# A change to a kernel

A Trainium2 kernel in raw Bass. Each change is traced through the code before it is run; then its result is given, and at the end why.

## The inputs

From the reference program:

~~~python
kernel_name = 'mk_gnn_preln_d4_gnn_r32_426ea2'
~~~

The reference program's inputs, by name, type and shape:

~~~text
x: float32 [3125, 128]
src: int32 [50000]
dst: int32 [50000]
edge_attr_64: float32 [50000, 64]
L0_gnn_W: float32 [128, 128]
L0_gnn_b: float32 [128]
L0_gnn_gamma: float32 [128]
L0_gnn_beta: float32 [128]
L1_gnn_Wq: float32 [128, 128]
L1_gnn_bq: float32 [128]
L1_gnn_Wk: float32 [128, 128]
L1_gnn_bk: float32 [128]
L1_gnn_Wv: float32 [128, 128]
L1_gnn_bv: float32 [128]
L1_gnn_We: float32 [64, 128]
L1_gnn_Wskip: float32 [128, 128]
L1_gnn_bskip: float32 [128]
L1_gnn_g1: float32 [128]
L1_gnn_b1: float32 [128]
L1_gnn_g2: float32 [128]
L1_gnn_b2: float32 [128]
L1_gnn_Wf1: float32 [128, 512]
L1_gnn_bf1: float32 [512]
L1_gnn_Wf2: float32 [512, 128]
L1_gnn_bf2: float32 [128]
L2_gnn_fc1_w: float32 [384, 128]
L2_gnn_attn_l1: float32 [3, 128]
L2_gnn_attn_r1: float32 [3, 128]
L2_gnn_res1_w: float32 [384, 128]
L2_gnn_bias1: float32 [3, 128]
L2_gnn_fc2_w: float32 [128, 384]
L2_gnn_attn_l2: float32 [1, 128]
L2_gnn_attn_r2: float32 [1, 128]
L2_gnn_res2_w: float32 [128, 384]
L2_gnn_bias2: float32 [1, 128]
L3_gnn_Wl0: float32 [128, 128]
L3_gnn_Wr0: float32 [128, 128]
L3_gnn_b0: float32 [128]
L3_gnn_g0: float32 [128]
L3_gnn_be0: float32 [128]
L3_gnn_rm0: float32 [128]
L3_gnn_rv0: float32 [128]
L3_gnn_Wl1: float32 [128, 128]
L3_gnn_Wr1: float32 [128, 128]
L3_gnn_b1: float32 [128]
L3_gnn_g1: float32 [128]
L3_gnn_be1: float32 [128]
L3_gnn_rm1: float32 [128]
L3_gnn_rv1: float32 [128]
~~~

## The kernel

This version passes the check below. Parts that the changes do not touch are left out, as marked.

~~~python
from contextlib import ExitStack
import concourse.bass as bass
import numpy as np
from concourse import mybir
F32 = mybir.dt.float32
BF16 = mybir.dt.bfloat16
I32 = mybir.dt.int32
ALU = mybir.AluOpType
ACT = mybir.ActivationFunctionType
AX_X = mybir.AxisListType.X
P = 128
N, E, D, ED = 3125, 50000, 128, 64
NT = -(-N // P)
NP = NT * P
TURN = 4
FIRST = NT % TURN
TURNS = [(0, FIRST)] + [(t, t + TURN) for t in range(FIRST, NT, TURN)]
NJ = len(TURNS)
GC = 4
NG = -(-E // (P * GC))
CH = NG * GC
EP = CH * P
QA = 4
CQ = CH // QA
H1, C1 = 8, 16
H2 = 3
FF = 4 * D
BIG = 1.0e30
EPS = 1e-5
BANK = 512
UNROLL = 4
WEIGHTED = {"attn": (H1, C1, 0.25), "gat1": (H2, D, 1.0), "gat2": (1, D, 1.0)}
PASSES = tuple(WEIGHTED)
DG = 4
NGRP = -(-N // DG)
STEPS = CH + NGRP - 2
HALF = NGRP // 2
KEYS = NT * DG
BATCH = 8
NB = -(-STEPS // BATCH)
PER = P // BATCH
NC = -(-STEPS // P)
LAST = P // DG
UNITS = (NC - 1) * DG + 1
assert STEPS - (NC - 1) * P <= LAST and NB * BATCH - (NC - 1) * P <= LAST
SPAN = [(max(0, c * P - (CH - 2)), min(NGRP, (c + 1) * P)) for c in range(NC)]
SPAN_AT = [sum(b - a for a, b in SPAN[:c]) for c in range(NC + 1)]
ENDW = SPAN[NC - 1][1] - SPAN[NC - 1][0]
SEL_W = SPAN_AT[NC] + (DG - 1) * ENDW
HI = 5
NPR = NG // 2
PB = 2 * GC
RB = 8
AHEAD = 2
BEHIND = 7
PIECES = NT // HI
XW = 3 * D + 2
FULL = E // P
WIDE = 2 * BATCH
HTURNS = -(-CH // WIDE)
DEG_LATE = NC - 2
RING = 9
SAME0 = 20
# ... lines 64 to 70 stand in the diff
NPIECE = len(PIECE)
LANDED = [max(i for i, q in enumerate(PIECE) if q[0] == c) + 1 for c in range(NC)]
assert NG % 2 == 0 and CH % QA == 0 and CQ <= P
def width(name):
    return WEIGHTED[name][0] * (WEIGHTED[name][1] + 1)
class Count:
    def __init__(self, sem, passes, n):
        self.sem = sem
        self.base = {p: n * i for i, p in enumerate(passes)}
    def at(self, p, i, back=0):
        return self.base[p] + i - back + 1
class RingSignal:
    def __init__(self, sems, passes, dmas=1, n=NG):
        self.sems, self.ring, self.each = sems, len(sems), 16 * dmas
        self.base, self.total = {}, [0] * len(sems)
        for p in passes:
            self.base[p] = list(self.total)
            for g in range(n):
                self.total[g % self.ring] += self.each
    def of(self, r):
        return self.sems[r % self.ring]
    def at(self, p, g, before=0):
        return (g // self.ring + 1 - before) * self.each + self.base[p][g % self.ring]
class Steps:
    def __init__(self, names, base, turns=1):
        assert len(set(names)) == len(names), names
        self.base, self.n = base, len(names)
        self.index = {name: i for i, name in enumerate(names)}
        self.end = base + turns * self.n
    def at(self, name, turn=0):
        return self.base + self.index[name] + turn * self.n
def ticks(stages):
    for i in range(-2, NPR + 2):
        for what, per, off in stages:
            n = per * i + off
            if 0 <= n < (NG if per == 2 else NPR):
                what(n)
class Order:
    def __init__(self, sem):
        self.sem, self.n, self.place, self.seq = sem, 0, {}, {}
    def lay(self, stage, *names, apart=()):
        self.seq[stage] = []
        for i in range(NJ + max(lag for _, lag in names)):
            for name, lag in names:
                j = i - lag
                if 0 <= j < NJ:
                    self.n += name not in apart
                    self.place[stage, name, j] = self.n
                    self.seq[stage].append((name, j))
    def at(self, stage, name, j=NJ - 1):
        return self.place[stage, name, j]
def in_turns(order, stage, **steps):
    assert set(steps) == {name for name, _ in order.seq[stage]}, (stage, set(steps))
    for name, j in order.seq[stage]:
        steps[name](j)
def gnn_stack_kernel(nc, out, x, src, dst, edge_attr_64, **w):
    ctx = ExitStack()
    with ctx:
        def sb(name, shape, dt=F32):
            return ctx.enter_context(nc.sbuf_tensor(name, shape, dt))
        def sem(name):
            return ctx.enter_context(nc.semaphore(name))
        def hbm(name, shape, dt=F32):
            return nc.dram_tensor(name, shape, dt, kind="Internal").ap()
        esrc = hbm("esrc", [EP], I32)
        edst = hbm("edst", [P + EP], I32)
        attr_given = hbm("attr_given", [EP, ED])
        eattr = hbm("eattr", [EP, ED])
        breaks = hbm("breaks", [CH + 1, P + 2])
        same_hbm = hbm("same_hbm", [NG, P, GC * P], BF16)
        q_tab = hbm("q_tab", [NP, D])
        row_tab = {"attn": hbm("t_attn", [NP, 2 * D]), "gat1": hbm("t_gat1", [NP, D + H2]),
                   "gat2": hbm("t_gat2", [NP, D + 1])}
        adj_hbm = hbm("adj_hbm", [NC, P, KEYS * P], BF16)
        starts = {"attn": hbm("starts_q", [EP + NP, D]), "gat1": hbm("starts_er1", [EP + NP, H2]),
                  "gat2": hbm("starts_er2", [EP + NP, 2])}
        er_tab = {"gat1": hbm("er_gat1", [NP, H2]), "gat2": hbm("er_gat2", [NP, 2])}
        ends = {p: hbm(f"ends_{p}", [EP + P + CH, width(p)]) for p in PASSES}
        ident = sb("ident", [P, P])
        ones = sb("ones", [P, P])
# ... lines 151 to 222 left out
        arena = sb("arena", [P, 29476])
# ... lines 224 to 297 left out
        late = carve(arena, {"v_parts": (P, (3, UNITS, D), BF16), "v_rows": (P, (2, DG, D), F32),
# ... lines 299 to 336 left out
        s_small, s_src, s_ones = sem("s_small"), sem("s_src"), sem("s_ones")
# ... lines 338 to 358 left out
        keys_t = sem("keys_t")
        hot_done = sem("hot_done")
        built = sem("built")
        adj_done = sem("adj_done")
        adj_out = [sem(f"adj_out{i}") for i in range(2)]
        adj_in = [sem(f"adj_in{i}") for i in range(RING)]
        spmm_done = sem("spmm_done")
        v_done = sem("v_done")
# ... lines 367 to 404 left out
        pe_o, act_o, dve_o, pool_o = (Order(sem(f"node_{e}")) for e in ("pe", "act", "dve", "pool"))
        act_o.lay("n0", ("hi", 0), ("mid", 1))
        dve_o.lay("n0", ("r1", 0), ("r2", 1))
# ... lines 408 to 422 left out
        act_o.lay("gat2", ("sda", 0), ("mid", 1), ("apa", 0), ("hi", 0))
        dve_o.lay("gat2", ("den", 0), ("rec", 0), ("num", 0), ("yr", 0), ("xad", 0), ("bna", 0), ("aga", 0), ("r1", 1),
                  ("rsa", 0), ("nma", 0), ("r2", 1))
        pe_o.lay("sage1", ("tr", 0), ("la", 0), ("lh", 0))
        act_o.lay("sage1", ("hc", 0), ("sc", 0), ("mid", 2), ("hi", 1))
        dve_o.lay("sage1", ("yh", 0), ("ya", 0), ("yb", 0), ("hs", 0), ("r1", 1), ("r2", 2))
# ... lines 429 to 446 left out
        bits_c, s_bits = own_chain("s_bits", ["and", "lo", "hi", "brk", "brk2"])
# ... lines 448 to 472 left out
        def split_at(order, b):
            return [(step, j) for step, j in order.seq["n0"]
                    if SPLIT_AT[step] + 3 * j // 2 == b]
# ... lines 476 to 512 left out
        def _(sp):
# ... lines 514 to 578 left out
            def store_adj(ch):
                sp.wait_ge(adj_done, min(NB, (ch + 1) * PER))
# ... lines 581 to 594 left out
            for g in range(NG):
# ... lines 596 to 598 left out
                if kept < NC - 1 and g == groups_by((kept + 1) * PER + 3):
# ... lines 600 to 608 left out
            sp.wait_ge(spmm_done, UNITS)
# ... lines 610 to 697 left out
            def load_adj(i):
                for n, (ch, t0, t1) in enumerate(PIECE):
                    u, step = i * NPIECE + n, (DG * P if ch < NC - 1 else P)
                    if u >= RING:
                        sp.wait_ge(spmm_done, UNITS + u - RING + 1)
                    sp.dma_start(ring[:, u % RING, 0:(t1 - t0) * step], adj_hbm[ch, :, t0 * step:t1 * step])\
# ... lines 704 to 707 left out
            for j in range(NJ):
                t0, t1 = TURNS[j]
                sp.wait_ge(dve_o.sem, dve_o.at("sage2", "yx", j))
                whole = min(t1, N // P)
                load(out[t0 * P:whole * P, :].rearrange("(t p) n -> p t n", p=P), x_sb[:, t0:whole, :])
                if whole < t1:
# ... lines 714 to 716 left out
        def _(pool):
# ... lines 718 to 795 left out
            g.memset(xs0[:, :, 3 * D:XW], 1.0).then_inc(s_ones, 1)
# ... lines 797 to 880 left out
        def _(act):
# ... lines 882 to 930 left out
            def keys_copied(c0, c1, lo_bank, key_bank):
                for k, (tile, b) in enumerate(((lo_t, lo_bank), (key_t, key_bank))):
                    act.wait_ge(keys_ps, (1 if c0 == 0 else 3) + k)
                    copy(tile[:, c0:c1, :].rearrange("p c s -> p (c s)"), ps[:, b * BANK:b * BANK + (c1 - c0) * P])\
                        .then_inc(keys_t, 1)
            keys_copied(0, SOON, 0, 1)
            def hi(j):
# ... lines 938 to 943 left out
            def mid(j):
                act.wait_ge(dve_o.sem, dve_o.at("n0", "r1", j))
                copy(split_of(j, 1), tiles(hn, j)).then_inc(act_o.sem, 1)
            act.wait_ge(s_brk, BRKS)
            for b in range(NB):
                ch, at = b // PER, b % PER * BATCH
                act.wait_ge(built, b + 1)
                if b % PER == 0 and ch >= 2:
                    act.wait_ge(spmm_done, (ch - 1) * DG)
# ... lines 953 to 957 left out
                copy(o.rearrange("p k (s e) -> p k s e", s=2),
                     bank(b % 2 * 2, 2).rearrange("p (s c) -> p s c", s=2)[:, :, 0:BATCH // 2 * KEYS]
                     .rearrange("p s (e k) -> p k s e", k=KEYS)).then_inc(adj_done, 1)
                if b == LATE_AT:
                    keys_copied(SOON, NC, 4, 6)
                for step, j in split_at(act_o, b):
                    (hi if step == "hi" else mid)(j)
                if b == NB // 2:
# ... lines 966 to 968 left out
            def pick(i):
                for dl in range(DG):
                    act.wait_ge(picked, i * 2 * DG + dl + 1)
                    copy(agg_t[:, dl:HALF * DG:DG], bank(dl)[:, 0:HALF]).then_inc(agg_done, 1)
            def split_rows(i):
                for ch in range(NC):
                    act.wait_ge(v_done, UNITS + i * NC + ch + 1)
# ... lines 976 to 1056 left out
            def deviation(stage, k, after):
                def step(j):
                    t0, t1 = TURNS[j]
                    act.wait_ge(dve_o.sem, dve_o.at(stage, after, j))
                    a.activation(sd[:, k, t0:t1], mv[:, k, t0:t1, 1], ACT.Sqrt, bias=eps_c[:, :]).then_inc(act_o.sem, 1)
# ... lines 1062 to 1129 left out
                                         bias=b1c[:, 0 if sign > 0 else 1, h:h + 1])
                    i.then_inc(act_o.sem, 1)
                return step
            def ex(j):
                act.wait_ge(act_o.sem, act_o.at("gat1", "neg", j))
                v = neg_b[:, j % 2, :, 0:count(j) * P]
                a.activation(v, v, ACT.Exp, scale=-1.0).then_inc(act_o.sem, 1)
            in_turns(act_o, "gat1", tc=heads_copy, neg=one_side(neg_b, -1.0), pos=one_side(pos_b, 1.0), ex=ex)
            edge_pass("gat2")
            def high(stage, after_eng, after):
                def step(j):
                    act.wait_ge(after_eng.sem, after_eng.at(stage, after, j))
                    copy(xs1[:, TURNS[j][0]:TURNS[j][1], 0, :], tiles(h_sb, j)).then_inc(act_o.sem, 1)
                return step
            def middle(stage):
                def step(j):
                    act.wait_ge(dve_o.sem, dve_o.at(stage, "r1", j))
                    copy(xs1[:, TURNS[j][0]:TURNS[j][1], 1, :], tiles(part2, j)).then_inc(act_o.sem, 1)
                return step
            in_turns(act_o, "gat2", sda=deviation("gat2", 0, "aga"), mid=middle("gat2"),
                     apa=normed("gat2", 0, "nma", x_sb, h_sb, ACT.Relu), hi=high("gat2", act_o, "apa"))
            def mean_in(stage):
                def step(j):
                    act.wait_ge(pe_o.sem, pe_o.at(stage, "la", j))
                    for k, t in enumerate(range(*TURNS[j])):
                        i = a.activation(h_sb[:, t, :], part(bank(6), k), ACT.Copy, scale=cnt_r[:, t:t + 1])
                    i.then_inc(act_o.sem, 1)
                return step
            for i, p in enumerate(("sage1", "sage2")):
                split_rows(i)
                pick(1 + i)
                hc = turned(p, "tr", lambda j: ht2[:, j % 2, 0:count(j) * P], lambda j: 4 + j % 2)
                if p == "sage1":
                    in_turns(act_o, p, hc=hc, sc=mean_in(p), mid=middle(p), hi=high(p, dve_o, "hs"))
                else:
                    in_turns(act_o, p, hc=hc, sc=mean_in(p))
        @block.tensor
        def _(pe):
            mm = nc.tensor.matmul
            c = chains["prep"]
            pe.wait_ge(s_steps, c.at("look_ps"))
            mm(ps[0:1, 0:1], falls[:, :], ones[0:CQ, 0:1], start=True, stop=True).then_inc(s_steps, 1)
            pe.wait_ge(s_steps, c.at("sort_pool"))
            unsorted_pe = pe.value_load(unsorted_i[0:1, 0:1], min_val=0, max_val=EP)
            with pe.If(unsorted_pe > 0):
                for step, mat in (("pre", upper), ("tot", ones)):
                    pe.wait_ge(s_sort, sort_c.at(step))
                    for n0 in range(0, NP, BANK):
                        n1 = min(n0 + BANK, NP)
                        i = mm(ps[:, n0:n1], mat[:, :], held[:, n0:n1], start=True, stop=True)
                    i.then_inc(s_sort, 1)
            pe.sem_inc(s_steps, 1)
            pe.wait_ge(s_steps, c.at("cols"))
            for a in range(QA):
                mm(ps[:, a * CQ:(a + 1) * CQ], src_rf[:, a, :], ident[0:CQ, 0:CQ], start=True, stop=True)
                i = mm(ps[:, BANK + a * CQ:BANK + (a + 1) * CQ], dst_rf[:, a, :], ident[0:CQ, 0:CQ], start=True, stop=True)
            i.then_inc(s_steps, 1)
            pe.wait_ge(s_steps, c.end)
            mm(ps[:, 2 * BANK:2 * BANK + CH], bc(ident[:, 0:1], [P, P]), dst_f[:, :], start=True, stop=True)\
                .then_inc(last_ps, 1)
            for a in range(QA):
                mm(ps[0:CQ, 6 * BANK + 400 + a:6 * BANK + 401 + a], dst_f[:, a * CQ:(a + 1) * CQ], ident[:, P - 1:P],
                   start=True, stop=True)
            mm(ps[0:H1, 6 * BANK:6 * BANK + CH], bc(ident[:, P - 1:P], [P, H1]), dst_f[:, :], start=True, stop=True)
            mm(ps[0:H1, 7 * BANK + 64:7 * BANK + 64 + CH], bc(ident[:, 0:1], [P, H1]), dst_f[:, :], start=True, stop=True)\
                .then_inc(s_bnd, 1)
            pe.wait_ge(step_cmp, 1)
            for turn in range(HTURNS):
                slot, n = turn % 2, min(WIDE, CH - turn * WIDE)
                pe.wait_ge(s_hot, turn + 1)
                for k in range(n):
                    i = mm(bank(7)[:, 0:NT], hot_lo[:, slot, :, k], hot_hi[:, slot, :, k],
                           start=turn == 0 and k == 0, stop=turn == HTURNS - 1 and k == n - 1, skip_group_check=True)
                i.then_inc(s_hist, 1)
            pe.wait_ge(step_keys, 1)
            def keys_of(c0, c1, lo_bank, key_bank):
                for tile, b in ((lo_s, lo_bank), (key_i, key_bank)):
                    for ch in range(c0, c1):
                        at = b * BANK + (ch - c0) * P
                        i = nc.tensor.transpose(ps[:, at:at + P], tile[:, ch, :].bitcast(F32) if tile is key_i else tile[:, ch, :],
# ... lines 1210 to 1227 stand in the diff
                if b >= 2:
                    pe.wait_ge(adj_done, b - 1)
                for e in range(BATCH):
                    at = (b % 2 * 2 + e // 4) * BANK + e % 4 * KEYS
                    i = mm(ps[:, at:at + KEYS], hot_e[:, b % 3, :, e], hot_k[:, b % 3, :, e], start=True, stop=True)
                i.then_inc(built, 1)
# ... lines 1234 to 1244 stand in the diff
                    if a0 < a1:
                        off = SPAN_AT[ch] - SPAN[ch][0]
                        g0 = half * HALF
                        i = mm(bank(2 + half)[0:DG, a0 - g0:a1 - g0], vdeg[:, ch, :], sel_b[:, off + a0:off + a1],
                               start=ch == DEG_FROM[half], stop=ch == DEG_TO[half], skip_group_check=True)
# ... lines 1250 to 1263 stand in the diff
            i.then_inc(s_in, 1)
            def in_degrees():
                pe.wait_ge(s_in, in_c.at("tiny"))
                for t in range(NT):
                    m = min(P, NGRP * DG - t * P)
                    i = mm(bank(7)[0:m, t:t + 1], by_dl[:, :, :].rearrange("d g e -> d (g e)")[:, t * P:t * P + m],
                           ones[0:DG, 0:1], start=True, stop=True)
                i.then_inc(s_in, 1)
            def in_sums():
                pe.wait_ge(s_in, in_c.at("cum_ps"))
                mm(bank(6)[:, 0:NT], upper[:, :], deg[:, 1, :], start=True, stop=True)
                mm(bank(6)[:, 32:32 + NT], ones[:, :], deg[:, 1, :], start=True, stop=True).then_inc(s_in, 1)
            def pick(i, p):
                pe.wait_ge(sel_done, i + 1)
                if i == 0:
                    pe.wait_ge(v_done, UNITS)
                else:
                    pe.wait_ge(v_done, UNITS + i * NC - 1)
                for half in range(2):
                    if i > 0:
                        low = [ch for ch in range(NC) if half == 1 or SPAN[ch][0] < HALF]
                        pe.wait_ge(v_low, (i - 1) * NC + low[-1] + 1)
                    for dl in range(DG):
                        if i == 0 and (half, dl) == (0, 2):
                            pe.wait_ge(s_in, in_c.at("tiny"))
                        if i == 0 and (half, dl) == (1, 0):
                            in_degrees()
                        if i == 0 and (half, dl) == (1, 1):
                            in_sums()
                        if i == 0 and (half, dl) == (1, 2):
                            pe.wait_ge(s_in, in_c.at("max"))
                        g0, g1 = half * HALF, (half + 1) * HALF
                        use = [ch for ch in range(NC) if SPAN[ch][0] < g1 and SPAN[ch][1] > g0]
                        for ch in use:
                            a0, a1 = max(SPAN[ch][0], g0), min(SPAN[ch][1], g1)
                            off = SPAN_AT[ch] - SPAN[ch][0]
                            if ch == NC - 1:
                                off += dl * ENDW
                            u = dl if ch < NC - 1 else 0
                            lhs = [v_early[:, ch, u, :]] if i == 0 else [v_parts[:, s, ch * DG + u, :] for s in range(3)]
                            for s, l in enumerate(lhs):
                                i_ = mm(bank(half * 4 + dl)[:, a0 - g0:a1 - g0], l, sel_of[p][:, off + a0:off + a1],
                                        start=ch == use[0] and s == 0, stop=ch == use[-1] and s == len(lhs) - 1,
                                        skip_group_check=True)
                        i_.then_inc(picked, 1)
                pe.wait_ge(agg_done, (i + 1) * 2 * DG)
            def stream(i):
                for n, (ch, t0, t1) in enumerate(PIECE):
                    u = i * NPIECE + n
                    pe.wait_ge(adj_in[u % RING], 16 * (u // RING + 1))
                    if ch == 0:
                        stage = "gat2" if i == 0 else "sage1"
                        pe.wait_ge(dve_o.sem, dve_o.at(stage, "r2", max(t1 - 1 - FIRST, -1) // TURN + 1))
                    if t0 == 0 and ch >= 2:
                        pe.wait_ge(v_done, UNITS + i * NC + ch - 1)
                    for t in range(t0, t1):
                        for dl in range(DG if ch < NC - 1 else 1):
                            at = ((t - t0) * DG + dl if ch < NC - 1 else t - t0) * P
                            m = mm(bank(ch % 2 * 4 + dl)[:, 0:3 * D], ring[:, u % RING, at:at + P],
                                   xs1[:, t, :, :].rearrange("p s c -> p (s c)"), start=t == 0, stop=t == NT - 1)
                    m.then_inc(spmm_done, 1)
            def edge_pass(p):
                W = width(p)
                heads, cols, _ = WEIGHTED[p]
                kh = PB * heads
                n_er = starts[p].shape[1]
                if p in er_all:
                    cs = chains["s_" + p]
                    pe.wait_ge(s_steps, cs.at("er_ps"))
                    for a in range(QA):
                        for h in range(n_er):
                            i = nc.tensor.transpose(ps[:, h * BANK + a * CQ:h * BANK + (a + 1) * CQ],
                                                    er_r[:, a, h:P * n_er:n_er], ident[0:CQ, 0:CQ])
                    i.then_inc(s_steps, 1)
                    pe.wait_ge(s_steps, cs.end)
                def attr_t(g):
                    pe.wait_ge(attr_in.of(g), attr_in.at(p, g))
                    if g >= 1:
                        pe.wait_ge(attr_sb_done.sem, attr_sb_done.at(p, g, 1))
                    for k in range(GC):
# ... lines 1344 to 1583 left out
        def _(dve):
# ... lines 1585 to 1705 left out
                def at(t):
                    return t[:, c0:c1, :]
# ... lines 1708 to 1737 left out
            def rest(j):
# ... lines 1739 to 1742 left out
                dve.wait_ge(act_o.sem, act_o.at("n0", "hi", j))
# ... lines 1744 to 1746 left out
            def lowest(j):
                dve.wait_ge(act_o.sem, act_o.at("n0", "mid", j))
# ... lines 1749 to 1765 left out
                last.then_inc(s_bn, 1)
            def spans(k):
                if k == 0:
                    dve.wait_ge(s_bnd, bnd_c.at("link"))
                    tt(span_m[:, 1, 1:CH], dst_fl[:, 0, 1:CH], dst_fl[:, 1, 0:CH - 1], ALU.is_equal)
                    tt(span_m[:, 0, :], dst_fl[:, 0, :], dst_fl[:, 1, :], ALU.is_equal).then_inc(s_bnd, 1)
                    dve.wait_ge(s_bnd, bnd_c.at("cont"))
                    tt(span_m[:, 0, :], span_m[:, 0, :], span_m[:, 1, :], ALU.mult).then_inc(s_bnd, 1)
                else:
                    dve.wait_ge(s_bnd, bnd_c.end)
                    ts(span_m[:, 2:4, :], span_m[:, 0:2, :], -1.0, BIG, ALU.add, ALU.mult)
                    v.tensor_copy(spread[:, :].rearrange("h (g c) -> h g c", c=C1),
                                  bc(ident[0:H1, 0:H1].rearrange("h (g c) -> h g c", c=1), [H1, H1, C1]))
                    for ch in range(NC):
                        i = ts(step_f[:, 1, ch:ch + 1], step_f[:, 2, ch:ch + 1], float(-SPAN[ch][0]), None, ALU.add)
                    i.then_inc(key_math, 1)
            in_loop = {b: [(rest if step == "r1" else lowest, j) for step, j in split_at(dve_o, b)] for b in range(NB)}
            for k, part_of in enumerate(key_steps(SOON, NC, key_late, step_keys)):
                in_loop[k].append((lambda part_of: part_of(), part_of))
            in_loop[SPANS_AT].append((spans, 0))
            in_loop[SPANS_AT + 1].append((spans, 1))
            in_loop[NB // 2 - 4].append((bn_step, "var"))
            for k, name in enumerate(("rs", "a", "b1", "b2", "b3")):
                in_loop[NB // 2 + 4 + 2 * k].append((bn_step, name))
            def hot_steps(b):
                if b >= 3:
                    dve.wait_ge(built, b - 2)
                at = b * BATCH
                lo = lo_t[:, at // P, at % P:at % P + BATCH]
                key = key_t[:, at // P, at % P:at % P + BATCH]
                tt(hot_e[:, b % 3, :, :], iota_rep[:, :, :], bc(lo.rearrange("p (a s) -> p a s", a=1), [P, P, BATCH]),
                   ALU.is_equal)
                tt(hot_k[:, b % 3, :, :], iota_rep[:, 0:KEYS, :],
                   bc(key.rearrange("p (a s) -> p a s", a=1), [P, KEYS, BATCH]), ALU.is_equal).then_inc(hot_done, 1)
            def same(g):
                r = g % UNROLL
                dve.wait_ge(dst_row_in.of(r), dst_row_in.at("gcn", g))
                if g >= UNROLL:
                    dve.wait_ge(same_out.of(r), same_out.at("gcn", g, 1))
                tt(same_b[:, r, :, :], dst_row[:, r, :, ::-1],
                   bc(dst_i[:, g * GC:(g + 1) * GC].rearrange("p (k c) -> p k c", c=1), [P, GC, P]), ALU.is_equal)\
                    .then_inc(same_done.sem, 1)
            def v_row(n):
                dve.wait_ge(spmm_done, n + 1)
                if n < UNITS - 1:
                    v.tensor_copy(vdeg[:, n // DG, n % DG:n % DG + 1], bank(4 + n % 4)[:, 3 * D:3 * D + 1])
                else:
                    for d in range(DG):
                        rows_d = slice(d * LAST, (d + 1) * LAST)
                        v.tensor_copy(vdeg[rows_d, NC - 1, d:d + 1], bank(4 + n % 4)[rows_d, 3 * D:3 * D + 1])
                v.reduce_sum(v_early[:, n // DG, n % DG, :],
                             bank(4 + n % 4)[:, 0:3 * D].rearrange("p (s c) -> p c s", s=3), axis=AX_X).then_inc(v_done, 1)
            def sel(p):
                v.memset(sel_of[p][:, SPAN_AT[NC - 1]:SEL_W], 0.0).then_inc(sel_zero, 1)
                for ch in range(NC):
                    g0, g1 = SPAN[ch]
                    if ch < NC - 1:
                        i = ts(sel_of[p][:, SPAN_AT[ch]:SPAN_AT[ch + 1]], grp_row[:, 0:g1 - g0], step_f[:, 1, ch:ch + 1],
                               None, ALU.is_equal)
                    else:
                        dve.wait_ge(sel_zero, 1 if p == "gcn" else 2)
                        for d in range(DG):
                            rows_d, at = slice(d * LAST, (d + 1) * LAST), SPAN_AT[ch] + d * ENDW
                            i = ts(sel_of[p][rows_d, at:at + ENDW], grp_row[rows_d, 0:ENDW], step_f[rows_d, 1, ch:ch + 1],
                                   None, ALU.is_equal)
                    if p == "gcn":
                        i = ts(sel_b[:, SPAN_AT[ch]:SPAN_AT[ch + 1]], grp_row[:, 0:g1 - g0], step_f[:, 1, ch:ch + 1], None,
                               ALU.is_equal)
                i.then_inc(sel_done, 1)
            def pick(i):
                for dl in range(DG):
                    dve.wait_ge(picked, i * 2 * DG + DG + dl + 1)
                    v.tensor_copy(agg_t[:, HALF * DG + dl:NGRP * DG:DG], bank(4 + dl)[:, 0:HALF]).then_inc(agg_done, 1)
            dve.wait_ge(keys_t, 2)
            done = 0
            for b in range(NB):
                if b == SOON * PER:
                    dve.wait_ge(keys_t, 4)
                hot_steps(b)
                for step, k in in_loop[b]:
# ... lines 1846 to 1852 stand in the diff
            dve.wait_ge(built, NB)
            sel("gcn")
            for k in range(done, UNITS):
                v_row(k)
            dve.wait_ge(adj_out[0], 16 * (NC // 2))
            dve.wait_ge(s_in, in_c.at("by_dl"))
            for half in range(2):
                i = tt(by_dl[:, half * HALF:(half + 1) * HALF, :],
                       bc(bank(2 + half)[0:DG, 0:HALF].rearrange("d (g e) -> d g e", e=1), [DG, HALF, DG]),
                       bc(ident[0:DG, 0:DG].rearrange("d (g e) -> d g e", g=1), [DG, HALF, DG]), ALU.mult)
            i.then_inc(s_in, 1)
            m = NGRP * DG - (NT - 1) * P
            dve.wait_ge(s_in, in_c.at("read"))
            v.tensor_copy(deg[:, 1, 0:NT - 1], bank(7)[:, 0:NT - 1])
            v.tensor_copy(deg[0:m, 1, NT - 1:NT], bank(7)[0:m, NT - 1:NT]).then_inc(s_in, 1)
            dve.wait_ge(s_in, in_c.at("tot"))
            v.tensor_copy(tot[:, :], bank(6)[:, 32:32 + NT]).then_inc(s_in, 1)
            v.tensor_copy(cum[:, :], bank(6)[:, 0:NT]).then_inc(s_in, 1)
            ts(norm[:, 1, :], deg[:, 1, :], 1.0, None, ALU.max).then_inc(s_in, 1)
            dve.wait_ge(s_in, in_c.at("scan"))
            v.tensor_tensor_scan(tot_x[:, :], ones[:, 0:NT], tot[:, :], 0.0, ALU.mult, ALU.add)
            v.reciprocal(cnt_r[:, :], norm[:, 1, :]).then_inc(s_in, 1)
            dve.wait_ge(s_in, in_c.at("ex"))
            tt(tot_x[:, :], tot_x[:, :], tot[:, :], ALU.subtract).then_inc(s_in, 1)
            dve.wait_ge(s_in, in_c.at("last"))
            tt(cum[:, :], tot_x[:, :], cum[:, :], ALU.add).then_inc(s_in, 1)
            dve.wait_ge(s_in, in_c.end)
            c = idx_c
            dve.wait_ge(s_idx, c.at("nz"))
            ts(n(0), deg[:, 1, :], 0.0, None, ALU.is_gt).then_inc(s_idx, 1)
            dve.wait_ge(s_idx, c.at("end"))
            stt(n(1), cum[:, :], -1.0, n(0), ALU.add, ALU.mult).then_inc(s_idx, 1)
            dve.wait_ge(s_idx, c.at("end_ii"))
            v.tensor_copy(ni(0), n(1)).then_inc(s_idx, 1)
            dve.wait_ge(s_idx, c.at("end_xor"))
            ts(ni(1), ni(0), P - 1, None, ALU.bitwise_xor).then_inc(s_idx, 1)
            dve.wait_ge(s_idx, c.at("end_f"))
            v.tensor_copy(n(2), ni(1)).then_inc(s_idx, 1)
            dve.wait_ge(s_idx, c.at("end_m"))
            stt(n(2), n(2), float(-EP), n(0), ALU.add, ALU.mult).then_inc(s_idx, 1)
            dve.wait_ge(s_idx, c.at("end_i"))
            ts(n(2), n(2), float(EP), None, ALU.add).then_inc(s_idx, 1)
            dve.wait_ge(s_idx, c.at("blk_i"))
            ts(ni(2), ni(0), 7, None, ALU.logical_shift_right).then_inc(s_idx, 1)
            dve.wait_ge(s_idx, c.at("blk_f"))
            v.tensor_copy(n(3), ni(2)).then_inc(s_idx, 1)
            dve.wait_ge(s_idx, c.at("start"))
            tt(n(4), cum[:, :], deg[:, 1, :], ALU.subtract).then_inc(s_idx, 1)
            dve.wait_ge(s_idx, c.at("inner"))
            stt(n(4), n(3), float(P), n(4), ALU.mult, ALU.is_ge).then_inc(s_idx, 1)
            dve.wait_ge(s_idx, c.at("blk_m"))
            tt(n(4), n(4), n(0), ALU.mult).then_inc(s_idx, 1)
            dve.wait_ge(s_idx, c.at("blk_n"))
            stt(n(3), n(3), float(EP + P), n(2), ALU.add, ALU.subtract).then_inc(s_idx, 1)
            dve.wait_ge(s_idx, c.at("gi_m"))
            tt(n(3), n(3), n(4), ALU.mult).then_inc(s_idx, 1)
            dve.wait_ge(s_idx, c.at("gi"))
            tt(end_i[:, :], n(3), n(2), ALU.add).then_inc(s_idx, 1)
            dve.wait_ge(s_idx, c.at("st_i"))
            tt(n(5), cum[:, :], deg[:, 1, :], ALU.subtract).then_inc(s_idx, 1)
            dve.wait_ge(s_idx, c.at("st_x"))
            v.tensor_copy(ni(3), n(5)).then_inc(s_idx, 1)
            dve.wait_ge(s_idx, c.at("st_f"))
            ts(ni(4), ni(3), P - 1, None, ALU.bitwise_xor).then_inc(s_idx, 1)
            dve.wait_ge(s_idx, c.at("id_f"))
            v.tensor_copy(n(6), node_i[:, :])
            v.tensor_copy(n(7), ni(4)).then_inc(s_idx, 1)
            dve.wait_ge(s_idx, c.at("st_d"))
            ts(n(6), n(6), float(EP), None, ALU.add).then_inc(s_idx, 1)
            dve.wait_ge(s_idx, c.at("st_m"))
            tt(n(7), n(7), n(6), ALU.subtract).then_inc(s_idx, 1)
            dve.wait_ge(s_idx, c.at("st_n"))
            tt(n(7), n(7), n(0), ALU.mult).then_inc(s_idx, 1)
            dve.wait_ge(s_idx, c.at("start_i"))
            tt(start_i[:, :], n(7), n(6), ALU.add).then_inc(s_idx, 1)
            dve.wait_ge(s_norm, norm_c.end)
            v.reciprocal(norm[:, 1, :], norm[:, 1, :]).then_inc(s_norm, 1)
            pick(0)
            dve.wait_ge(s_load, LOADED)
            def edge_pass(p):
# ... lines 1933 to 2079 left out
            def inverse(stage, k, after):
                def step(j):
                    t0, t1 = TURNS[j]
                    dve.wait_ge(act_o.sem, act_o.at(stage, after, j))
                    v.reciprocal(rs[:, k, t0:t1], sd[:, k, t0:t1]).then_inc(dve_o.sem, 1)
                return step
            def offset(stage, k, after):
                def step(j):
                    t0, t1 = TURNS[j]
                    dve.wait_ge(dve_o.sem, dve_o.at(stage, after, j))
                    stt(nm[:, k, t0:t1], mv[:, k, t0:t1, 0], -1.0, rs[:, k, t0:t1], ALU.mult, ALU.mult).then_inc(dve_o.sem, 1)
# ... lines 2091 to 2115 left out
            def weighted(p):
                heads, nc_, _ = WEIGHTED[p]
                W0 = heads * nc_
                def views(j):
                    t0, t1 = TURNS[j]
                    a = tiles(agg_of(p), j)
                    r = rec[:, :, t0 * heads:t1 * heads].rearrange("p s (k h c) -> p s k h c", h=heads, c=1)
# ... lines 2123 to 2130 left out
                def recip(j):
                    dve.wait_ge(dve_o.sem, dve_o.at(p, "den", j))
                    t0, t1 = TURNS[j]
                    v.reciprocal(rec[:, 1, t0 * heads:t1 * heads], rec[:, 0, t0 * heads:t1 * heads]).then_inc(dve_o.sem, 1)
                def num(j):
                    dve.wait_ge(dve_o.sem, dve_o.at(p, "rec", j))
                    _, n, _, r1 = views(j)
                    o = tiles(y_attn, j).rearrange("p k (h c) -> p k h c", h=heads) if p == "attn" else n
                    tt(o, n, bc(r1, [P, count(j), heads, nc_]), ALU.mult).then_inc(dve_o.sem, 1)
# ... lines 2140 to 2184 left out
            def split2(stage):
                def step(j):
                    x_j = xs1[:, TURNS[j][0]:TURNS[j][1], :, :]
                    dve.wait_ge(act_o.sem, act_o.at(stage, "mid", j))
                    tt(x_j[:, :, 2, :], tiles(part2, j), x_j[:, :, 1, :], ALU.subtract).then_inc(dve_o.sem, 1)
                return step
            in_turns(dve_o, "gat2", **weighted("gat2"),
# ... lines 2192 to 2195 left out
                     nma=offset("gat2", 0, "rsa"), r1=split1("gat2", "hi"), r2=split2("gat2"))
            for i, p in enumerate(("sage1", "sage2")):
# ... lines 2198 to 2203 left out
                for ch in range(NC):
                    dve.wait_ge(spmm_done, UNITS + i * NPIECE + LANDED[ch])
                    if ch >= 2:
                        dve.wait_ge(v_low, i * NC + ch - 1)
                    for dl in range(DG if ch < NC - 1 else 1):
                        k = v.reduce_sum(v_late[:, ch % 2, dl, :],
                                         bank(ch % 2 * 4 + dl)[:, 0:3 * D].rearrange("p (s c) -> p c s", s=3), axis=AX_X)
                    k.then_inc(v_done, 1)
# ... lines 2212 to 2223 left out
                if p == "sage1":
# ... lines 2225 to 2227 left out
                    in_turns(dve_o, p, yh=yh, ya=ya, yb=yb, hs=hs, r1=split1(p, "hi"), r2=split2(p))
# ... lines 2229 to 2250 left out
~~~

## The check

Each version is built for the chip and then run in the instruction-level simulator with its race detector on. The run must end, and the outputs must be finite and agree with the reference within bounds. A version can fail by a data race, a semaphore race, a deadlock, NaN or inf, wrong values, a read of memory that it has not written, or a refusal by the build. The simulator fills memory that was never written with NaN and refuses most reads of bytes that still belong to an earlier tile.

## Change 1, to the kernel above

~~~diff
--- before.py
+++ after.py
@@ -64,7 +64,9 @@
 SOON = 2
 LATE_AT = 5
 SPANS_AT = 40
-SPLIT_AT = {"hi": 4, "r1": 7, "mid": 7, "r2": 9}
+SPLIT_AT = {"hi": 3, "r1": 6, "mid": 6, "r2": 7}
+PER_UNIT = PER // DG
+FOLD_AT = PER + 7
 def groups_by(b):
     return max(0, b - SAME0) * NG // (NB - SAME0)
 PIECE = [(c, t, t + HI) for c in range(NC - 1) for t in range(0, NT, HI)] + [(NC - 1, 0, 13), (NC - 1, 13, NT)]
@@ -1210,18 +1212,23 @@
                                                 ident[:, :])
                     i.then_inc(keys_ps, 1)
             keys_of(0, SOON, 0, 1)
-            def spmm(ch, dl):
-                n = ch * DG + dl
-                pe.wait_ge(adj_done, min(NB, (ch + 1) * PER))
-                if n == 0:
-                    pe.wait_ge(dve_o.sem, dve_o.at("n0", "r2"))
-                    pe.wait_ge(s_ones, 1)
-                if n >= 4:
-                    pe.wait_ge(v_done, n - 3)
-                for t in range(NT):
+            def spmm(n, t0, t1):
+                ch, dl = n // DG, n % DG
+                if t0 == 0:
+                    pe.wait_ge(adj_done, min(NB, (ch + 1) * PER))
+                    if n == 0:
+                        pe.wait_ge(keys_t, 4)
+                        pe.wait_ge(dve_o.sem, dve_o.at("n0", "r2"))
+                        pe.wait_ge(s_ones, 1)
+                    if n >= 4:
+                        pe.wait_ge(v_done, n - 3)
+                for t in range(t0, t1):
                     lhs = adj[:, ch % 2, t * DG + dl, :] if ch < NC - 1 else adj_end[:, t * P:(t + 1) * P]
                     i = mm(bank(4 + n % 4)[:, 0:3 * D + 1], lhs, xs0[:, t, 0:3 * D + 1], start=t == 0, stop=t == NT - 1)
-                i.then_inc(spmm_done, 1)
+                if t1 == NT:
+                    i.then_inc(spmm_done, 1)
+            def quarter(k):
+                return k % PER_UNIT * NT // PER_UNIT, (k % PER_UNIT + 1) * NT // PER_UNIT
             pe.wait_ge(keys_t, 2)
             for b in range(NB):
                 pe.wait_ge(hot_done, b + 1)
@@ -1234,11 +1241,9 @@
                 if b == LATE_AT:
                     pe.wait_ge(step_keys, 2)
                     keys_of(SOON, NC, 4, 6)
-                if b >= PER + 3 and b % 8 == 3:
-                    if b == PER + 3:
-                        pe.wait_ge(keys_t, 4)
-                    for n in range((b - PER - 3) // 4, (b - PER - 3) // 4 + 2):
-                        spmm(n // DG, n % DG)
+                if b > PER:
+                    k = b - PER - 1
+                    spmm(k // PER_UNIT, *quarter(k))
             def degrees(ch):
                 for half in range(2):
                     a0, a1 = max(SPAN[ch][0], half * HALF), min(SPAN[ch][1], (half + 1) * HALF)
@@ -1250,14 +1255,17 @@
                 return i
             DEG_FROM = [min(c for c in range(NC) if SPAN[c][0] < (h + 1) * HALF and SPAN[c][1] > h * HALF) for h in range(2)]
             DEG_TO = [max(c for c in range(NC) if SPAN[c][0] < (h + 1) * HALF and SPAN[c][1] > h * HALF) for h in range(2)]
-            for n in range((NB - PER - 2) // 4, UNITS):
+            for k in range(NB - PER - 1, (UNITS - 1) * PER_UNIT + 1):
+                n = k // PER_UNIT
                 if n == UNITS - 1:
                     pe.wait_ge(sel_done, 1)
                     pe.wait_ge(adj_done, NB)
                     pe.wait_ge(v_done, DEG_LATE * DG)
                     for ch in range(DEG_LATE):
                         degrees(ch)
-                spmm(n // DG, n % DG)
+                    spmm(n, 0, NT)
+                else:
+                    spmm(n, *quarter(k))
             pe.wait_ge(v_done, UNITS)
             for ch in range(DEG_LATE, NC):
                 i = degrees(ch)
@@ -1846,7 +1854,7 @@
                     step(k)
                 for g in range(groups_by(b), groups_by(b + 1)):
                     same(g)
-                if b >= PER + 5 and b % 4 == 1:
+                if b >= FOLD_AT and (b - FOLD_AT) % PER_UNIT == 0:
                     v_row(done)
                     done += 1
             dve.wait_ge(key_math, 5)
~~~

### Trace

1. The hunks, in order.
   - `SPLIT_AT` goes from 4/7/7/9 to 3/6/6/7. This moves the n0 steps on the Scalar and Vector queues (`hn`, the split tiles, `act_o.sem`, `dve_o.sem`). `PER_UNIT` and `FOLD_AT` are new.
   - `spmm(n, t0, t1)` works on part of a unit. It touches `adj`, `adj_end`, `xs0`, banks 4 to 7 and `spmm_done`. `quarter` gives the range.
   - The PE loop runs one quarter per batch from b = PER + 1.
   - The PE tail loop runs over quarters.
   - The DVE loop calls `v_row` from `FOLD_AT`, every `PER_UNIT` batches.

2. Constants. NT = 25, FIRST = 1 and NJ = 7. CH = 392, NGRP = 782 and STEPS = 1172, so NB = 147. PER = 16, NC = 10, UNITS = 37, KEYS = 100, PER_UNIT = 4, FOLD_AT = 23.

3. Quarter coverage. `k * 25 // 4` gives 0, 6, 12, 18, 25, so the ranges are 0-6, 6-12, 12-18 and 18-25. `start=t == 0` and `stop=t == NT - 1` each occur once per unit, and `spmm_done` rises once, when `t1 == NT`. The loop covers k = 0 (b = 17) to 129 (b = 146). The tail covers 130 to 144, and k = 144 gives n = 36, done whole. All 37 units are run once.

4. Can interleaved batches disturb an open accumulation? The batch matmuls use banks `b % 2 * 2 + e // 4`, which are 0 to 3. Units use `bank(4 + n % 4)`. By the Trainium skill's PSUM page, `first_mm` clears only the bank of its own output, so open sums in banks 4 to 7 keep their bits. The late key transposes start in banks 4 and 6, and `pe.wait_ge(keys_t, 4)` precedes unit 0. This closes.

5. Is `adj` overwritten while a later quarter still reads it? ACT at b = 16c waits for `spmm_done >= (c - 1) * 4`, which covers every unit of chunk c - 2, the former user of the slot. Unit 4c - 5 ends at PE b = 20 + 4(4c - 5) = 16c, after the `built` increment of that batch. ACT's wait can therefore be met. At b = 144 it needs 32, and unit 31 ends at b = 144. The guard holds without a cycle.

6. Do the folds deadlock? `v_row(m)` runs at DVE b = 23 + 4m and unit m ends at PE b = 20 + 4m, whose `hot_done` value has already been issued. Unit n starts at PE b = 17 + 4n and waits for `v_done >= n - 3`, supplied by `v_row(n - 4)` at DVE b = 7 + 4n. In-loop folds run at b = 23 to 143, which is 31 of them, and the remaining six follow in `range(done, UNITS)`. No cycle appears.

7. Next the n0 schedule. `split_at` picks steps where `SPLIT_AT[step] + 3 * j // 2 == b`. The offsets for j = 0..6 are 0, 1, 3, 4, 6, 7, 9. `Order.lay` numbers the steps in the order of its sequence, and a wait uses that number. Does the issue order still equal the numbered order?

8. ACT: the sequence is hi0, hi1, mid0, hi2, mid1, hi3, mid2, hi4 and so on to mid6. New batches are 3, 4, 6, 6, 7, 7, 9, 9, 10, 10, 12, 12, 13, 15. These never decrease, and `split_at` keeps sequence order inside a batch. ACT numbers remain true.

9. DVE: `dve_o.lay("n0", ("r1", 0), ("r2", 1))` gives r1_0 = 1, r1_1 = 2, r2_0 = 3, r1_2 = 4, r2_1 = 5, r1_3 = 6, r2_2 = 7, r1_4 = 8, r2_3 = 9, r1_5 = 10, r2_4 = 11, r1_6 = 12, r2_5 = 13, r2_6 = 14. The new r1 batches are 6, 7, 9, 10, 12, 13, 15, and the r2 batches are 7, 8, 10, 11, 13, 14, 16.
   - r1_2 (number 4) is issued at b = 9, but r2_1 (number 5) is issued at b = 8.
   - The issue order is r1_0, r1_1, r2_0, r2_1, r1_2, r1_3, r2_2, r2_3, r1_4 and so on. The fourth increment therefore comes from r2_1, the eighth from r2_3 and the twelfth from r2_5.
   - With the old values, r1_2 and r2_1 both fell at b = 10, in sequence order, so the numbers agreed.

10. Who relies on number 4? ACT's `mid(j)` does `act.wait_ge(dve_o.sem, dve_o.at("n0", "r1", j))` and then `copy(split_of(j, 1), tiles(hn, j))`. For j = 2 the wait is for 4, which r2_1 meets at DVE b = 8. r1_2, the `rest(2)` that makes the residual `mid(2)` is meant to copy, raises the semaphore only to 5. The store line of `rest` is left out, but the wait names r1 as the producer of what `mid` copies.

11. Does another wait order `mid(2)` after `rest(2)`? ACT runs `mid(2)` at b = 9, after `act.wait_ge(built, 10)`. That stands on `hot_done` 10, raised by `hot_steps(9)`, which precedes the `in_loop[9]` steps. So the chain ends just before `rest(2)` on the DVE queue. `built` 11 comes later on PE and ACT does not wait for it there. Nothing printed orders the pair. The same holds for `mid(4)` (wait 8, met by r2_3 at b = 11, with r1_4 at b = 12) and `mid(6)` (wait 12, met by r2_5, with r1_6 at b = 15).

12. Does the swapped order hang anything first? r2_1 waits for ACT mid1, issued at ACT b = 7 and itself waiting for DVE 2, so it proceeds. PE's wait for n0 r2 at j = 6 is number 14, still the last increment, issued at DVE b = 16 before unit 0 at b = 17. There is no deadlock. The increments all come from one in-order queue, so the semaphore itself is not raced. The fault is in the memory that the count protects.

13. Weighing. The quarter split, slot reuse and folds all close. The DVE renumbering leaves ACT's read of `hn` for turns 2, 4 and 6 unordered against the DVE residual write on every schedule. Stale values may or may not result, but the race detector should meet the unordered pair first. The forecast is a data race on `hn`.

Verdict before the run: it fails with a data race (chance of passing: 5 in 100).

### Result

The version failed with a data race.

~~~text
RaceCondition: Single-core race (core 0)
READ(arena) without proper synchronization with prior op WRITE(arena) which is DVE instruction #145, but this READ is only synchronized with DVE instructions through #144.
Prior Instruction I-23998 : DVE TensorScalarPtr wait:S[node_act]>=4 out=[dt.float32@arena_set+18265:[[29476, 128], [1, 128]]] in=[dt.float32@h_sb_set+640:[[3200, 128], [1, 128]], dt.float32@norm_set+5:[[50, 128], [1, 1]], dt.bfloat16@arena_set+27530:[[58952, 128], [1, 128]]] op0=AluOpType.mult reverse0=False op1=AluOpType.subtract reverse1=False apply_transpose=False is_tensor_scalar_addr=False is_scalar_tensor_tensor=True is_tensor_tensor_scan=False negate_second_output=False 
Current Instruction I-7404 : ACT Activation wait:S[node_dve]>=4 out=[dt.bfloat16@arena_set+27658:[[58952, 128], [386, 4], [1, 128]]] in=[dt.float32@arena_set+18265:[[29476, 128], [1, 512]], 0, 1, 0] func=ActivationFunctionType.Copy  update:S[node_act]++1
~~~

## Trying a fix

Steps 9 to 11 found it. `S[node_dve]>=4` is `mid(2)` reading arena+18265; the write behind `S[node_act]>=4`, with `h_sb_set+640` (tile 5), is `rest(2)`. The lag `r2` minus `r1` must be 2 or 3 batches; this change made it 1.

~~~diff
--- before.py
+++ after.py
@@ -65,5 +65,5 @@
 LATE_AT = 5
 SPANS_AT = 40
-SPLIT_AT = {"hi": 3, "r1": 6, "mid": 6, "r2": 7}
+SPLIT_AT = {"hi": 3, "r1": 6, "mid": 6, "r2": 8}
 PER_UNIT = PER // DG
 FOLD_AT = PER + 7
~~~

The `r1` batches stay 6, 7, 9, 10, 12, 13, 15 and `r2` becomes 8, 9, 11, 12, 14, 15, 17, so issue order matches the numbers for every turn. The last `r2` now falls at batch 17, where unit 0 starts; its `mid` is at ACT batch 15 and `hot_steps(17)` precedes it, so no cycle appears. What remains is a fault in left-out lines, such as a shared arena range reached earlier. Chance of passing: 88 in 100.

The patched version passed the check.

The patched version passed, so the race is gone in the simulator; it was not run on a chip. The patch cures the fault: each n0 count on the Vector queue is again raised by its own step, with no wait added. The bound stated before the run, a lag of 2 or 3 batches, is what keeps the laid order; the safety of `mid` needs only the lower bound of 2, since a larger lag issues no `r1` later than its number. The patch gives up one batch of the earlier `r2`: the last falls at 17, not 16, though still before the original 18. The ACT table needs no mending, since its `hi` and `mid` batches never decrease in laid order.

## Why change 1 failed

`Order.lay` fixes the numbers, while `SPLIT_AT[step] + 3 * j // 2` fixes the issue order, and the wait for an `r1` covers it only if that step is issued no later than its number. The old values 7 and 9 protected `mid(2)`: r1 of turn 2 and r2 of turn 1 both fell at batch 10, where `split_at` keeps the laid order. A chip could be harmed too: by the code nothing printed makes ACT wait for that write, and the Trainium skill's overview says that engines synchronize only through semaphores.

The trace in hindsight. The forecast was right. Step 9 decided it by comparing the laid numbers with the batches, and steps 10 and 11 named the pair. They rested partly on left-out lines of `rest`; the message settles that doubt, since it reports a write by `rest(2)` to bytes that `mid(2)` reads through `tiles(hn, j)`, at `arena` offset 18265. It also agrees with step 11, which ended ACT's coverage just before `rest(2)`. The message does not name the same inversions at turns 4 and 6; the patched version issues those turns in laid order.

To carry over. When a table of batch offsets sets the issue order of steps whose semaphore numbers were laid out separately, list both orders turn by turn for each engine. A wait for a step's number protects that step's data only if the step is among the first that many increments issued. Keeping the two orders the same is sufficient for this; a swap that makes no awaited step later than its number does not break it.
